# Router gate matmul reworked into column-tiled partial products with a selection matmul, its operands sharing the b2 staging buffer

A Trainium2 kernel in raw Bass, reviewed for correctness before it was run.

## The reference

~~~python
import numpy as np
import jax
import jax.numpy as jnp
def _softmax(x, axis=-1):
    return jax.nn.softmax(x, axis=axis)
def _gelu(x):
    return jax.nn.gelu(x, approximate=True)
def _silu(x):
    return jax.nn.silu(x)
def _sigmoid(x):
    return jax.nn.sigmoid(x)
def _layernorm(x, axis=-1, eps=1e-05):
    m = jnp.mean(x, axis=axis, keepdims=True)
    v = jnp.var(x, axis=axis, keepdims=True)
    return (x - m) / jnp.sqrt(v + eps)
def _scatter_add(tgt, idx, src, axis=0):
    return tgt.at[idx].add(src)
def _segment_sum(src, seg, n):
    return jax.ops.segment_sum(src, seg, n)
kernel_name = 'mk_pixart_resid_d1_seqx_r4_c5c29e'
def setup_inputs(seed: int=0):
    np.random.seed(seed)
    _w = jnp.asarray
    def _rec_inputs():
        import jax
        import jax.numpy as jnp
        _rk = jax.random.key(seed)
        x = -0.0002928 + 1 * jax.random.normal(jax.random.fold_in(_rk, 1), (8, 256, 512), jnp.float32)
        _lenS = 256 - jax.random.randint(jax.random.fold_in(_rk, 7), (8,), 0, max(1, 256 // 4) + 1, jnp.int32)
        _lenS2 = 256 - jax.random.randint(jax.random.fold_in(_rk, 8), (8,), 0, max(1, 256 // 4) + 1, jnp.int32)
        _ctx_2048P = jax.random.normal(jax.random.fold_in(_rk, 11), (8, 16, 512), jnp.float32)
        _ctx_2048c = jax.random.dirichlet(jax.random.fold_in(_rk, 511), 0.3 * jnp.ones((16,), jnp.float32), (8, 256))
        _ctx_2048t = jnp.einsum('bsk,bkd->bsd', _ctx_2048c, _ctx_2048P)
        _ctx_2048t = _ctx_2048t * jax.lax.rsqrt(jnp.mean(jnp.square(_ctx_2048t)) + 1e-12) * 0.953939
        ctx_2048 = -1.39393e-06 + 0.999914 * (_ctx_2048t + 0.3 * jax.random.normal(jax.random.fold_in(_rk, 611), (8, 256, 512), jnp.float32))
        itok_B_779_1933 = jax.random.randint(jax.random.fold_in(_rk, 12), (8,), 779, 1934, jnp.int32)
        return (x, ctx_2048, itok_B_779_1933)
    x, ctx_2048, itok_B_779_1933 = _rec_inputs()
    def _L0_xcond_setup():
        import jax, jax.numpy as jnp
        import numpy as np
        NUM_HEADS = 8
        HEAD_DIM = 64
        AVG_K_LENGTH = 20
        SCALE = 1.0 / (HEAD_DIM ** 0.5 * float(np.log(AVG_K_LENGTH)))
        key = jax.random.key(seed)
        k1, k2, k3, k4 = jax.random.split(key, 4)
        B, HD, LQ, LK = (4, NUM_HEADS * HEAD_DIM, 512, 512)
        q = jax.random.normal(k1, (B, HD, LQ), dtype=jnp.float32)
        k = jax.random.normal(k2, (B, HD, LK), dtype=jnp.float32)
        v = jax.random.normal(k3, (B, HD, LK), dtype=jnp.float32)
        k_length = jax.random.randint(k4, (B,), 128, LK + 1, dtype=jnp.int32)
        return {'q': q, 'k': k, 'v': v, 'k_length': k_length}
    _L0_xcond_all = _L0_xcond_setup()
    _L0_xcond_in = {k: v for k, v in _L0_xcond_all.items() if k in ()}
    del _L0_xcond_all
    def _L0_ffn_setup():
        import jax, jax.numpy as jnp
        import numpy as np
        from jax import lax
        DIM = 512
        E = 8
        K = 2
        RANK = 32
        CAP_FACTOR = 1.25
        def gelu(x):
            return jax.nn.gelu(x, approximate=False)
        def _moe_forward(x, gate_w, w1, b1, w2, b2, wd, wu, sw1, sb1, sw2, sb2, swd, swu):
            B, S, D = x.shape
            T = B * S
            cap = max(1, int(T * CAP_FACTOR / E))
            xt = x.reshape(T, D)
            logits = xt @ gate_w
            probs_full = jax.nn.softmax(logits, axis=-1)
            top_p, top_i = lax.top_k(probs_full, K)
            out = jnp.zeros_like(xt)
            for k in range(K):
                e = top_i[:, k]
                w = top_p[:, k]
                onehot = jax.nn.one_hot(e, E, dtype=jnp.int32)
                pos_all = jnp.cumsum(onehot, axis=0) - 1
                pos = jnp.take_along_axis(pos_all, e[:, None], axis=1)[:, 0]
                keep = pos < cap
                pos_c = jnp.where(keep, pos, cap)
                buf = jnp.zeros((E, cap, D), x.dtype).at[e, pos_c].set(xt * keep[:, None].astype(x.dtype), mode='drop')
                h = gelu(jnp.einsum('ecd,edf->ecf', buf, w1) + b1[:, None, :])
                y = jnp.einsum('ecf,efd->ecd', h, w2) + b2[:, None, :]
                a = jnp.einsum('ecr,erd->ecd', gelu(jnp.einsum('ecd,edr->ecr', buf, wd)), wu)
                y = y + a
                tok = y[e, jnp.minimum(pos_c, cap - 1)]
                out = out + tok * keep[:, None].astype(x.dtype) * w[:, None]
            sh = gelu(xt @ sw1 + sb1) @ sw2 + sb2
            sh = sh + gelu(xt @ swd) @ swu
            out = out + 0.2 * sh
            return out.reshape(B, S, D)
        key = jax.random.key(seed)
        ks = jax.random.split(key, 16)
        s = 0.02
        d, h = (DIM, 4 * DIM)
        inp = {'x': jax.random.normal(ks[0], (4, 512, d), dtype=jnp.float32), 'gate_w': jax.random.normal(ks[1], (d, E), dtype=jnp.float32) * s, 'w1': jax.random.normal(ks[2], (E, d, h), dtype=jnp.float32) * s, 'b1': jnp.zeros((E, h), dtype=jnp.float32), 'w2': jax.random.normal(ks[3], (E, h, d), dtype=jnp.float32) * s, 'b2': jnp.zeros((E, d), dtype=jnp.float32), 'wd': jax.random.normal(ks[4], (E, d, RANK), dtype=jnp.float32) * s, 'wu': jax.random.normal(ks[5], (E, RANK, d), dtype=jnp.float32) * s, 'sw1': jax.random.normal(ks[6], (d, h), dtype=jnp.float32) * s, 'sb1': jnp.zeros((h,), dtype=jnp.float32), 'sw2': jax.random.normal(ks[7], (h, d), dtype=jnp.float32) * s, 'sb2': jnp.zeros((d,), dtype=jnp.float32), 'swd': jax.random.normal(ks[8], (d, RANK), dtype=jnp.float32) * s, 'swu': jax.random.normal(ks[9], (RANK, d), dtype=jnp.float32) * s}
        return inp
    _L0_ffn_all = _L0_ffn_setup()
    _L0_ffn_in = {k: v for k, v in _L0_ffn_all.items() if k in ('gate_w', 'w1', 'b1', 'w2', 'b2', 'wd', 'wu', 'sw1', 'sb1', 'sw2', 'sb2', 'swd', 'swu')}
    del _L0_ffn_all
    return {'x': x, 'ctx_2048': ctx_2048, 'itok_B_779_1933': itok_B_779_1933, 'L0_ffn_gate_w': _L0_ffn_in['gate_w'], 'L0_ffn_w1': _L0_ffn_in['w1'], 'L0_ffn_b1': _L0_ffn_in['b1'], 'L0_ffn_w2': _L0_ffn_in['w2'], 'L0_ffn_b2': _L0_ffn_in['b2'], 'L0_ffn_wd': _L0_ffn_in['wd'], 'L0_ffn_wu': _L0_ffn_in['wu'], 'L0_ffn_sw1': _L0_ffn_in['sw1'], 'L0_ffn_sb1': _L0_ffn_in['sb1'], 'L0_ffn_sw2': _L0_ffn_in['sw2'], 'L0_ffn_sb2': _L0_ffn_in['sb2'], 'L0_ffn_swd': _L0_ffn_in['swd'], 'L0_ffn_swu': _L0_ffn_in['swu']}
def reference(x, ctx_2048, itok_B_779_1933, L0_ffn_gate_w, L0_ffn_w1, L0_ffn_b1, L0_ffn_w2, L0_ffn_b2, L0_ffn_wd, L0_ffn_wu, L0_ffn_sw1, L0_ffn_sb1, L0_ffn_sw2, L0_ffn_sb2, L0_ffn_swd, L0_ffn_swu):
    import jax
    import jax.numpy as jnp
    def _L0_xcond_ref(q, k, v, k_length):
        import jax, jax.numpy as jnp
        import numpy as np
        NUM_HEADS = 8
        HEAD_DIM = 64
        AVG_K_LENGTH = 20
        SCALE = 1.0 / (HEAD_DIM ** 0.5 * float(np.log(AVG_K_LENGTH)))
        b, hd, lq = q.shape
        lk = k.shape[-1]
        d = hd // NUM_HEADS
        qh = q.reshape(b, NUM_HEADS, d, lq)
        kh = k.reshape(b, NUM_HEADS, d, lk)
        vh = v.reshape(b, NUM_HEADS, d, lk)
        s = SCALE * jnp.log(k_length.astype(jnp.float32))[:, None, None, None]
        attn = jnp.einsum('bhdq,bhdk->bhqk', qh, kh)
        attn = jax.nn.softmax(s * attn, axis=-1)
        out = jnp.einsum('bhqk,bhdk->bhdq', attn, vh)
        return out.reshape(b, hd, lq)
    def _L0_ffn_ref(x, gate_w, w1, b1, w2, b2, wd, wu, sw1, sb1, sw2, sb2, swd, swu):
        import jax, jax.numpy as jnp
        import numpy as np
        from jax import lax
        DIM = 512
        E = 8
        K = 2
        RANK = 32
        CAP_FACTOR = 1.25
        def gelu(x):
            return jax.nn.gelu(x, approximate=False)
        def _moe_forward(x, gate_w, w1, b1, w2, b2, wd, wu, sw1, sb1, sw2, sb2, swd, swu):
            B, S, D = x.shape
            T = B * S
            cap = max(1, int(T * CAP_FACTOR / E))
            xt = x.reshape(T, D)
            logits = xt @ gate_w
            probs_full = jax.nn.softmax(logits, axis=-1)
            top_p, top_i = lax.top_k(probs_full, K)
            out = jnp.zeros_like(xt)
            for k in range(K):
                e = top_i[:, k]
                w = top_p[:, k]
                onehot = jax.nn.one_hot(e, E, dtype=jnp.int32)
                pos_all = jnp.cumsum(onehot, axis=0) - 1
                pos = jnp.take_along_axis(pos_all, e[:, None], axis=1)[:, 0]
                keep = pos < cap
                pos_c = jnp.where(keep, pos, cap)
                buf = jnp.zeros((E, cap, D), x.dtype).at[e, pos_c].set(xt * keep[:, None].astype(x.dtype), mode='drop')
                h = gelu(jnp.einsum('ecd,edf->ecf', buf, w1) + b1[:, None, :])
                y = jnp.einsum('ecf,efd->ecd', h, w2) + b2[:, None, :]
                a = jnp.einsum('ecr,erd->ecd', gelu(jnp.einsum('ecd,edr->ecr', buf, wd)), wu)
                y = y + a
                tok = y[e, jnp.minimum(pos_c, cap - 1)]
                out = out + tok * keep[:, None].astype(x.dtype) * w[:, None]
            sh = gelu(xt @ sw1 + sb1) @ sw2 + sb2
            sh = sh + gelu(xt @ swd) @ swu
            out = out + 0.2 * sh
            return out.reshape(B, S, D)
        return _moe_forward(x, gate_w, w1, b1, w2, b2, wd, wu, sw1, sb1, sw2, sb2, swd, swu)
    x = x + _L0_xcond_ref(_layernorm(x, axis=-1), ctx_2048, ctx_2048, itok_B_779_1933)
    x = x + _L0_ffn_ref(_layernorm(x, axis=-1), L0_ffn_gate_w, L0_ffn_w1, L0_ffn_b1, L0_ffn_w2, L0_ffn_b2, L0_ffn_wd, L0_ffn_wu, L0_ffn_sw1, L0_ffn_sb1, L0_ffn_sw2, L0_ffn_sb2, L0_ffn_swd, L0_ffn_swu)
    return x
_drawn_inputs = setup_inputs
def setup_inputs(seed=0):
    import zlib
    import numpy as np
    out = dict(_drawn_inputs(seed))
    spreads = {'L0_ffn_b1': (0.0, 0.734),
     'L0_ffn_b2': (0.0, 0.387),
     'L0_ffn_sb1': (0.0, 0.8),
     'L0_ffn_sb2': (0.0, 0.545)}
    factors = {'L0_ffn_wd': 8.0, 'L0_ffn_wu': 8.0, 'L0_ffn_swd': 8.0, 'L0_ffn_swu': 8.0}
    for name, (base, spread) in spreads.items():
        noise = np.random.default_rng([zlib.crc32(name.encode()), seed]).standard_normal(out[name].shape)
        drawn = base * np.exp(spread * noise) if base else spread * noise
        out[name] = jnp.asarray(drawn.astype(out[name].dtype))
    for name, factor in factors.items():
        out[name] = (out[name] * factor).astype(out[name].dtype)
    return out
~~~

## The kernel before

This version passed the check below.

Parts that the change does not touch are left out, as marked.

~~~python
from contextlib import ExitStack
import concourse.bass as bass
from concourse import mybir
import itertools
import numpy as np
F32 = mybir.dt.float32
BF16 = mybir.dt.bfloat16
I32 = mybir.dt.int32
ALU = mybir.AluOpType
ACT = mybir.ActivationFunctionType
X_AXIS = mybir.AxisListType.X
P = 128
B, C, L = 8, 256, 512
T, D = B * C, L
HEADS, HD = 8, 32
GROUPS = T // P
GH = P // HD
QT = L // P
UNITS = GH * QT
SCALE = 1.0 / (64 ** 0.5 * float(np.log(20)))
EPS = 1e-5
E, TOPK, RANK = 8, 2, 32
F = 4 * D
CAP = int(T * 1.25 / E)
SLOTS = TOPK * CAP
CH = SLOTS // P
KB, FB = D // P, F // P
PASS = 256
FIRST = [0, *range(1, GROUPS, PASS // P), GROUPS]
PASSES = len(FIRST) - 1
DROPPED = 1 << 14
STACK = 6
WIDE = RANK * 3
RANK_TILES = P // RANK
RANK_COLS = SLOTS // RANK_TILES
NX, NS = 4, 4
NPH = 8
NST = 3
WINDOWS = GROUPS // 2
SUMMED = [2, *range(4, GROUPS)]
EARLY = 8
LATE = 8
PREP = 3
ONES = 3
PARTS = [0, 10, 14, GROUPS]
MOST = max(b - a for a, b in zip(PARTS, PARTS[1:]))
ROWS = T + SLOTS
# ... lines 48 to 54 left out
def work_order():
# ... lines 56 to 58 left out
    def prepare(g, pause=4):
        for name, gaps in (("stats", 1), ("aggr", 1), ("rstd", pause), ("norm", 1), ("x_hi", 2), ("x_lo", 1), ("c_lo", 1), ("bounce", 1)):
            add(name, g)
            for _ in range(gaps):
                yield
    def value_step(g, t):
        for k in (1,) if g in SUMMED else range(2):
            add("values", g, t, k)
    def average(g):
        for k in range(3):
            add("den", g, k)
            yield
        add("attn", g)
        yield
        add("resid", g)
        yield
    def norm2(g):
        for name, gaps in (("stats2", 1), ("aggr2", 1), ("rstd2", 4), ("norm2", 1)):
            add(name, g)
            for _ in range(gaps):
                yield
    def rows2(g):
        for name in ("x2_hi", "x2_lo"):
            add(name, g)
            yield
    def tokens(g):
        last = g == GROUPS - 1
        for _ in range(2 if last else 3):
            yield
        add("turn", g)
        for _ in range(3):
            yield
        add("gate", g)
        yield
        if last:
            add("logit", g)
            yield
            add("xt_lo", g)
        else:
            add("xt_lo", g)
            yield
            add("logit", g)
    def max_rows(g):
        add("rows", g)
        for h in range(GH):
            yield
            add("row", g, h)
    def scores(first, last):
        for n in range(first, last):
            g, i = divmod(n, UNITS)
            add("score", g, i % GH * QT + i // GH if g == 0 else i)
            yield
    def shared_up(p):
        add("rank", p)
        yield
        for fb in range(FB):
            add("up", p, fb)
            yield
    def shared_down(p, c):
        for fb in range(FB):
            add("down", p, c, fb)
            if fb == FB - 1:
                add("y", p, c)
            yield
    def route(part):
        for k in range(19 + PARTS[part + 1] - PARTS[part]):
            add("route", part, k)
            yield
        for _ in range((4, 12, 24)[part]):
            yield
        add("place", part)
        for k in range(10):
            add("slot", part, k)
            yield
    def scatter(part):
        for g in range(PARTS[part], PARTS[part + 1]):
            for k in range(TOPK):
                add("scatter", g, k)
                for _ in range(1 if part == len(PARTS) - 2 else 2):
                    yield
    def one_of(streams, n=1):
        for _ in range(n):
# ... lines 141 to 271 left out
    QUARTERS = (4, 8, 13, 18, 23, 28)
# ... lines 273 to 387 left out
def build(nc, x, ctx_in, itok, gate_w, w1, b1, w2, b2, wd, wu, sw1, sb1, sw2, sb2, swd, swu, out):
    stack = ExitStack()
    with stack:
        def sb(name, shape, dt):
            return stack.enter_context(nc.sbuf_tensor(name, shape, dt))
        def sem(name):
            return stack.enter_context(nc.semaphore(name))
        mm, tr = nc.tensor.matmul, nc.tensor.transpose
        dv, ac, gp = nc.vector, nc.scalar, nc.gpsimd
        x_rows = x.rearrange("b c l -> (b c) l")
        ctx_rows = ctx_in.rearrange("b c l -> (b c) l")
        parts_dram = nc.dram_tensor("split_parts", [2, 4, P, L], BF16, kind="Internal").ap()
        xn_rows = nc.dram_tensor("normed_rows", [ROWS, 2 * D], BF16, kind="Internal").ap()
        table = nc.dram_tensor("slot_table", [E * SLOTS, 2], I32, kind="Internal").ap()
        w1h, w1l = sb("w1h", [P, KB, F], BF16), sb("w1l", [P, KB, F], BF16)
        w2h, w2l = sb("w2h", [P, FB, D], BF16), sb("w2l", [P, FB, D], BF16)
        wdf = sb("wdf", [P, KB, RANK], F32)
        wdh, wdl = sb("wdh", [P, KB, WIDE], BF16), sb("wdl", [P, KB, WIDE], BF16)
        wuf, wus = sb("wuf", [WIDE, D], F32), sb("wus", [P, D], BF16)
        hidden = sb("hidden", [P, 2 * FB * SLOTS], BF16)
        hh, hl = (hidden[:, k * FB * SLOTS:(k + 1) * FB * SLOTS].rearrange("p (f n) -> p f n", n=SLOTS) for k in range(2))
        hf = [sb(f"hf{i}", [P, SLOTS], F32) for i in range(2)]
        low = [sb(f"low{i}", [P, SLOTS], BF16) for i in range(2)]
        lowf = sb("lowf", [WIDE, SLOTS], F32)
        yout = [sb(f"yout{i}", [P, D], F32) for i in range(3)]
        ident = sb("ident", [P, P], F32)
        identb = sb("identb", [P, P], BF16)
        before = sb("before", [P, P], BF16)
        ones = sb("ones", [P, P], BF16)
        ones_f = sb("ones_f", [P, HD], F32)
        half, zero = sb("half", [P, 1], F32), sb("zero", [P, 1], F32)
        b1rows, b1cols = sb("b1rows", [P, P], F32), sb("b1cols", [P, E * FB], F32)
        sb1rows, sb1cols = sb("sb1rows", [FB, P], F32), sb("sb1cols", [P, FB], F32)
        b2f = sb("b2f", [E + 1, D], F32)
        b2parts = sb("b2parts", [E + 1, 3, D], BF16)
        gate = sb("gate", [P, KB, E], F32)
        logits = sb("logits", [P, GROUPS, E], F32)
        slots = sb("slots", [P, E, CH, 2], I32)
        counts, late_count = sb("counts", [1, TOPK * E], I32), sb("late_count", [1, 1], I32)
        base = nc.sbuf_base
        offset = [base + (-base) % 64]
        limit = nc.sbuf_usable_end
        def at(name, shape, dt, size):
            n = size
            for s in shape[1:]:
                n *= s
            t = nc.alloc_sbuf_tensor_at(name, shape, dt, offset=offset[0])
            offset[0] += n + (-n) % 64
            if offset[0] > limit:
                raise ValueError(f"{name} ends at {offset[0]}, {limit} is the limit")
            return t
        xt_stage = nc.alloc_sbuf_tensor_at("xt_stage", [P, 2048], F32, offset=offset[0])
        xth = [at(f"xth{i}", [P, KB, PASS], BF16, 2) for i in range(2)]
        xtl = [at(f"xtl{i}", [P, KB, PASS], BF16, 2) for i in range(2)]
        gathered_start = offset[0]
        xin = [at(f"xin{i}", [P, L], F32, 4) for i in range(NX)]
        cin = [at(f"cin{i}", [P, L], F32, 4) for i in range(2)]
        xn = at("xn", [P, L], F32, 4)
        routing_start = offset[0]
        QS, KS = zip(*[[at(f"{n}{i}", [P, GH, L], BF16, 2) for n in ("QS", "KS")] for i in range(NS)])
        VT = [at(f"VT{i}", [P, L], F32, 4) for i in range(2)]
# ... lines 449 to 458 left out
        MS = at("MS", [P, UNITS, HD], BF16, 2)
# ... lines 460 to 494 left out
        PB = stack.enter_context(nc.psum_tensor("banks", [P, 8, 512], F32))
        def bank(i):
            return PB[:, i, :]
        s_pool = sem("s_pool")
        s_dve = sem("s_dve")
        s_act = sem("s_act")
        s_fills = sem("s_fills")
        s_scale = sem("s_scale")
        s_b2 = sem("s_b2")
        s_bias, s_biasc = sem("s_bias"), sem("s_biasc")
        s_small = sem("s_small")
        s_x = [sem(f"s_xin{i}") for i in range(NX)]
        s_c = [sem(f"s_cin{i}") for i in range(2)]
        s_eps, s_rstd, s_eps2, s_rstd2 = (sem(n) for n in ("s_eps", "s_rstd", "s_eps2", "s_rstd2"))
        s_norm, s_xhi, s_xth = sem("s_norm"), sem("s_xhi"), sem("s_xth")
        s_xlo, s_clo, s_khi = sem("s_xlo"), sem("s_clo"), sem("s_khi")
        s_parts, s_first_parts = sem("s_parts"), [sem(f"s_first_parts{i}") for i in range(2)]
        s_stack = [sem(f"s_stack{i}") for i in range(NS)]
        s_vt, s_vtc = sem("s_vt"), sem("s_vtc")
        s_score, s_max, s_ms, s_rows, s_row = (sem(n) for n in ("s_score", "s_max", "s_ms", "s_rows", "s_row"))
        s_st, s_exp = sem("s_st"), sem("s_exp")
        s_sum, s_ones = sem("s_sum"), sem("s_ones")
        s_pv, s_den, s_attn, s_out = (sem(n) for n in ("s_pv", "s_den", "s_attn", "s_out"))
        s_x1st = [sem(f"s_x1st{i}") for i in range(NX)]
        s_x2, s_x2r = sem("s_x2"), sem("s_x2r")
        s_x2st = [sem(f"s_x2st{i}") for i in range(2)]
        s_x2t, s_x2tc, s_gate, s_logit, s_xt = (sem(n) for n in ("s_x2t", "s_x2tc", "s_gate", "s_logit", "s_xt"))
        s_rank, s_low, s_up, s_gelu, s_rgelu = (sem(n) for n in ("s_rank", "s_low", "s_up", "s_gelu", "s_rgelu"))
        s_hha, s_hl = sem("s_hha"), sem("s_hl")
        s_down, s_y = sem("s_down"), sem("s_y")
        s_yst = [sem(f"s_yst{i}") for i in range(3)]
        s_last = sem("s_last")
        s_hstage = [sem(f"s_hstage{i}") for i in range(8)]
        s_stage = [sem(f"s_stage{i}") for i in range(NST)]
        s_whi, s_wlo, s_wlog = sem("s_whi"), sem("s_wlo"), sem("s_wlog")
        s_wd, s_wdc, s_wu, s_wuc, s_rankb = (sem(n) for n in ("s_wd", "s_wdc", "s_wu", "s_wuc", "s_rankb"))
        s_iota, s_fill, s_zero, s_spare = sem("s_iota"), sem("s_fill"), sem("s_zero"), sem("s_spare")
        s_rsub, s_rexp, s_counted, s_place, s_chosen, s_entry = (
            sem(n) for n in ("s_rsub", "s_rexp", "s_counted", "s_place", "s_chosen", "s_entry"))
        s_counts = sem("s_counts")
        s_scatter, s_table, s_others = sem("s_scatter"), sem("s_table"), sem("s_others")
        s_gather = [sem(f"s_gather{c}") for c in range(CH)]
        s_turned = sem("s_turned")
        s_ytc, s_yt = sem("s_ytc"), sem("s_yt")
        CONSTANTS, FILLS = 9, NS + 3
        plan = work_order()
        nth, kinds = {}, {}
        for unit in plan:
            kinds[unit[0]] = kinds.get(unit[0], 0) + 1
            nth[unit] = kinds[unit[0]]
        score_bank, score_before, in_bank, taken = {}, {}, {}, [0, 0]
        for unit in plan:
# ... lines 547 to 602 left out
        def sync_program(sp):
# ... lines 604 to 609 left out
            for unit in plan:
                kind = unit[0]
                if kind == "load":
                    g = unit[1]
                    rows = slice(P * g, P * g + P)
                    if g >= NX:
                        sp.wait_ge(s_x2, g - NX + 1)
                        sp.wait_ge(s_x1st[g % NX], 16 * (g // NX))
                    dma(xin[g % NX][:, :], x_rows[rows, :]).then_inc(s_x[g % NX], 16)
                elif kind == "c_load":
                    g = unit[1]
                    rows = slice(P * g, P * g + P)
                    if g >= 2:
                        sp.wait_ge(s_clo, g - 1)
                        sp.wait_ge(s_khi, g - 1)
                        sp.wait_ge(s_vt, g - 1)
                    dma(cin[g % 2][:, :], ctx_rows[rows, :]).then_inc(s_c[g % 2], 16)
                elif kind == "small":
                    dma(scale_i[:, :], itok.rearrange("(a b) -> a b", a=1).partition_broadcast(P).rearrange("p a b -> p (a b)")).then_inc(s_small, 16)
                    dma(gate[:, :, :], gate_w.rearrange("(k p) e -> p k e", p=P)).then_inc(s_small, 16)
                    dma(b1rows[:, :], b1.rearrange("e (c p) -> (e c) p", p=P)).then_inc(s_small, 16)
                    dma(sb1rows[:, :], sb1.rearrange("(c p) -> c p", p=P)).then_inc(s_small, 16)
                    dma(b2f[0:E, :], b2).then_inc(s_small, 16)
                    dma(b2f[E:E + 1, :], sb2.rearrange("(a d) -> a d", a=1)).then_inc(s_small, 16)
                elif kind == "store":
                    g = unit[1]
# ... lines 636 to 668 left out
                elif kind == "rank_load":
                    dma(wdf[:, :, :], swd.rearrange("(k p) r -> p k r", p=P)).then_inc(s_wd, 16)
                    for j in range(3):
                        dma(wuf[j * RANK:(j + 1) * RANK, :], swu).then_inc(s_wu, 16)
                elif kind == "wd" and unit[1] < E:
                    e = unit[1]
                    sp.wait_ge(s_wdc, nth[unit] - 1)
                    dma(wdf[:, :, :], wd[e].rearrange("(k p) r -> p k r", p=P)).then_inc(s_wd, 16)
                elif kind == "wu":
                    e = unit[1]
                    if e == E:
                        sp.wait_ge(s_b2, 1)
                        sp.wait_ge(s_fills, FILLS)
                    else:
                        sp.wait_ge(s_wuc, nth[unit] - 1)
                        sp.wait_ge(s_down, down_no(PASSES - 1) if e == 0 else e_down_no(e - 1, KB - 1))
                        for j in range(3):
                            dma(wuf[j * RANK:(j + 1) * RANK, :], wu[e]).then_inc(s_wu, 16)
                    for j in range(3):
                        dma(wus[96 + j:97 + j, :], b2parts[e:e + 1, j, :]).then_inc(s_rankb, 16)
# ... lines 689 to 700 left out
                elif kind == "spare_rows":
                    sp.wait_ge(s_zero, 1)
                    for c in range(CH):
                        rows = slice(T + c * P, T + c * P + P)
                        dma(xn_rows[rows, :], zrows).then_inc(s_spare, 16)
                        dma(out[rows, :], zrows.bitcast(F32)).then_inc(s_spare, 16)
                elif kind == "first_stages":
                    sp.wait_ge(s_exp, UNITS * (GROUPS - 1))
                    for n in range(NST):
                        load_quarter(n)
                elif kind == "experts":
                    sp.wait_ge(s_pv, GROUPS * QT)
                    sp.wait_ge(s_exp, GROUPS * UNITS)
                    sp.wait_ge(s_logit, GROUPS)
                    sp.wait_ge(s_xt, GROUPS)
                    sp.wait_ge(s_scatter, 16 * GROUPS * TOPK)
# ... lines 717 to 719 left out
                elif kind == "turn_x":
# ... lines 721 to 724 left out
                    for a, turned in enumerate((eth[e % 2], etl[e % 2])):
                        dma(turned[:, :, c * P:c * P + P], xg[:, c, a * D:a * D + D], transpose=True).then_inc(s_turned, 16)
                elif kind == "e_split":
                    j = unit[1]
# ... lines 729 to 744 left out
        def pool_program(pool):
            gp.memset(ident[:, :], 0.0).then_inc(s_pool, 1)
            pool.wait_ge(s_pool, 1)
            gp.affine_select(out=ident[:, :], in_=ident[:, :], compare_op=ALU.not_equal, fill=1.0,
                             base=0, pattern=[[-1, P]], channel_multiplier=1).then_inc(s_pool, 1)
            pool.wait_ge(s_pool, 2)
            gp.tensor_copy(identb[:, :], ident[:, :]).then_inc(s_pool, 1)
            gp.memset(before[:, :], 0.0).then_inc(s_pool, 1)
            pool.wait_ge(s_pool, 4)
            gp.affine_select(out=before[:, :], in_=before[:, :], compare_op=ALU.is_ge, fill=1.0,
                             base=0, pattern=[[-1, P]], channel_multiplier=1).then_inc(s_pool, 1)
            gp.memset(ones[:, :], 1.0).then_inc(s_pool, 1)
            gp.memset(ones_f[:, :], 1.0).then_inc(s_pool, 1)
            gp.memset(half[:, :], -0.5).then_inc(s_pool, 1)
            gp.memset(MS[:, :, :], 0.0).then_inc(s_pool, 1)
            pool.wait_ge(s_pool, CONSTANTS)
            stores = 0
            for unit in plan:
                kind = unit[0]
                if kind == "rstd":
                    g = unit[1]
                    pool.wait_ge(s_eps, g + 1)
                    gp.tensor_tensor(mv[:, 0, 3:4], mv[:, 0, 2:3], half[:, :], ALU.pow).then_inc(s_rstd, 1)
                elif kind == "rstd2":
                    g = unit[1]
                    pool.wait_ge(s_eps2, g + 1)
                    gp.tensor_tensor(mv[:, 1, 3:4], mv[:, 1, 2:3], half[:, :], ALU.pow).then_inc(s_rstd2, 1)
                elif kind == "fills":
                    if unit[1] == 0:
                        pool.wait_ge(s_clo, 2)
                    else:
                        pool.wait_ge(s_wlog, lows_by_fills)
                    for i in range(2 * unit[1], 2 * unit[1] + 2):
                        gp.memset(KS[i][96:P, :, :], 1.0).then_inc(s_fills, 1)
                        pool.wait_ge(s_fills, i + 1)
                    if unit[1] == 0:
                        continue
                    gp.memset(wus[96:P, :], 0.0).then_inc(s_fills, 1)
                    pool.wait_ge(s_fills, NS + 1)
                    for i in range(2):
                        gp.memset(low[i][96:P, :], 1.0).then_inc(s_fills, 1)
                        pool.wait_ge(s_fills, NS + 2 + i)
                elif kind == "w_lo":
                    _, n, a = unit
                    q = n % 4
                    dst_hi, dst_lo = (w1h, w1l) if n < 4 else (w2h, w2l)
                    cols = (slice(None), slice(q * 512, q * 512 + 512)) if n < 4 else (slice(q * 4, q * 4 + 4), slice(None))
                    pool.wait_ge(s_whi, n + 1)
                    if n >= 4:
                        pool.wait_ge(s_wlog, 12 if n < 6 else 16)
                    whole, hi, lo = (hstage[n].rearrange("p (a w) -> p a w", w=512), dst_hi[:, cols[0], cols[1]],
                                     dst_lo[:, cols[0], cols[1]])
                    gp.tensor_tensor(lo[:, a], whole[:, a], hi[:, a], ALU.subtract).then_inc(s_wlog, 1)
                elif kind == "y":
                    _, p, c = unit
                    g = FIRST[p] + c
                    pool.wait_ge(s_y, g + 1)
                    pool.wait_ge(s_x1st[g % NX], 16 * (g // NX + 1))
                    gp.dma_start(out[P * g:P * g + P, :], yout[g % 3][:, :], accum_op=ALU.add).then_inc(s_yst[g % 3], 16)
                    stores += 1
                elif kind == "start_routing":
                    gp.iota(rank_of_e[:, :], pattern=[[-1, E]], base=E, channel_multiplier=0,
                            allow_small_or_imprecise_dtypes=True).then_inc(s_iota, 1)
                    gp.iota(first_slot[:, :], pattern=[[SLOTS, E]], base=0, channel_multiplier=0,
                            allow_small_or_imprecise_dtypes=True).then_inc(s_iota, 1)
                    gp.memset(empty[:, :, 1], 0).then_inc(s_iota, 1)
                    gp.iota(empty[:, :, 0].rearrange("p (e c) -> p e c", c=CH), pattern=[[0, E], [P, CH]], base=T,
                            channel_multiplier=1).then_inc(s_iota, 1)
                    for k in range(TOPK):
                        gp.iota(entry[:, :, k, 0], pattern=[[P, GROUPS]], base=0, channel_multiplier=1).then_inc(s_iota, 1)
                elif kind == "spare_rows":
                    pool.wait_ge(s_khi, GROUPS - 1)
                    pool.wait_ge(s_clo, GROUPS - 1)
                    pool.wait_ge(s_vtc, GROUPS - 1)
                    gp.memset(zrows, 0.0).then_inc(s_zero, 1)
                elif kind == "scatter":
                    _, g, k = unit
# ... lines 822 to 830 left out
                elif kind == "gather":
# ... lines 832 to 845 left out
                    for c in range(CH):
                        gp.indirect_dma_start(out=xg[:, c, :], out_offset=None, in_=xn_rows,
                                              in_offset=bass.IndirectOffsetOnAxis(ap=slots[:, e, c, 0:1], axis=0),
                                              bounds_check=ROWS - 1, oob_is_err=True).then_inc(s_gather[c], 16)
                elif kind == "e_y":
                    _, e, c = unit
# ... lines 852 to 860 left out
        def act_program(act):
            act.wait_ge(s_pool, CONSTANTS)
            for unit in plan:
# ... lines 864 to 905 left out
                elif kind == "turn":
                    g = unit[1]
                    act.wait_ge(s_x2t, g + 1)
                    if g:
                        act.wait_ge(s_xt, g)
                        act.wait_ge(s_gate, g)
                    ac.activation(x2t[:, :, :].rearrange("p k t -> p (k t)"), bank(turn_bank[g]), ACT.Copy).then_inc(s_x2tc, 1)
                elif kind == "gate":
                    g = unit[1]
# ... lines 915 to 918 left out
                    if p >= 2:
                        act.wait_ge(s_up, up_no(p - 2, FB - 1))
                    ac.activation(xth[p % 2][:, :, col:col + P], x2t[:, :, :], ACT.Copy).then_inc(s_xth, 1)
                elif kind == "w_split":
                    n = unit[1]
# ... lines 924 to 1028 left out
        def dve_program(dve):
# ... lines 1030 to 1035 left out
            for unit in plan:
# ... lines 1037 to 1080 left out
                elif kind == "fills" and unit[1] == 0:
                    dve.wait_ge(s_small, 96)
                    dv.tensor_copy(scale_f[:, :], scale_i[:, :]).then_inc(s_scale, 1)
                elif kind == "scales":
# ... lines 1085 to 1089 left out
                elif kind == "b2_parts":
# ... lines 1091 to 1095 left out
                    dve.wait_ge(s_dve, chain)
                    dv.tensor_tensor(b2parts[:, 2, :], b2f[:, :], b2parts[:, 1, :], ALU.subtract).then_inc(s_b2, 1)
                elif kind == "score":
                    _, g, i = unit
# ... lines 1100 to 1152 left out
                    if g >= 2:
                        dve.wait_ge(s_x2t, g - 1)
                    dv.tensor_scalar(x2s[g % 2][:, :], xin[g % NX][:, :], mv[:, 1, 0:1], mv[:, 1, 3:4],
                                     ALU.subtract, ALU.mult).then_inc(s_x2, 1)
                elif kind == "x2_hi":
                    g = unit[1]
                    dve.wait_ge(s_x2, g + 1)
                    if g >= 2:
                        dve.wait_ge(s_x2st[g % 2], 16 * (g // 2))
                    link(dv.tensor_copy(x2r[g % 2][:, 0, :], x2s[g % 2][:, :]))
                    mark_x2 = chain
                elif kind == "x2_lo":
                    g = unit[1]
                    dve.wait_ge(s_dve, mark_x2)
                    dv.tensor_tensor(x2r[g % 2][:, 1, :], x2s[g % 2][:, :], x2r[g % 2][:, 0, :], ALU.subtract).then_inc(s_x2r, 1)
                elif kind == "xt_lo":
                    g = unit[1]
                    p, col = pass_of(g)
                    dve.wait_ge(s_x2tc, g + 1)
                    dve.wait_ge(s_xth, g + 1)
                    dv.tensor_tensor(xtl[p % 2][:, :, col:col + P], x2t[:, :, :], xth[p % 2][:, :, col:col + P],
                                     ALU.subtract).then_inc(s_xt, 1)
                elif kind == "logit":
                    g = unit[1]
                    dve.wait_ge(s_gate, g + 1)
                    dv.tensor_copy(logits[:, g, :], bank(turn_bank[g])[:, 0:E]).then_inc(s_logit, 1)
                elif kind == "wd":
                    e, n = unit[1], nth[unit]
                    dve.wait_ge(s_wd, 16 * n)
                    if e < E:
                        dve.wait_ge(s_rank, PASSES + e)
                    copies = 3 if e == E else 1
                    for j in range(copies):
                        link(dv.tensor_copy(wdh[:, :, j * RANK:(j + 1) * RANK], wdf[:, :, :]))
                    dve.wait_ge(s_dve, chain)
                    for j in range(copies):
                        issued = dv.tensor_tensor(wdl[:, :, j * RANK:(j + 1) * RANK], wdf[:, :, :],
                                                  wdh[:, :, j * RANK:(j + 1) * RANK], ALU.subtract)
                        if j == copies - 1:
                            issued.then_inc(s_wdc, 1)
                elif kind == "wu":
                    e, n = unit[1], nth[unit]
                    dve.wait_ge(s_wu, 48 * n)
                    if e < E:
                        dve.wait_ge(s_down, down_no(PASSES - 1) if e == 0 else e_down_no(e - 1, KB - 1))
                    link(dv.tensor_copy(wus[0:WIDE, :], wuf[:, :]))
                    dve.wait_ge(s_dve, chain)
                    dv.tensor_tensor(wus[64:96, :], wuf[64:96, :], wus[64:96, :], ALU.subtract).then_inc(s_wuc, 1)
                elif kind in ("rank", "e_rank"):
                    m = unit[1] if kind == "rank" else PASSES + unit[1]
# ... lines 1203 to 1212 left out
                    else:
                        link(dv.tensor_copy(o[0:RANK, :], lowf[0:RANK, :]))
                        link(dv.tensor_copy(o[2 * RANK:3 * RANK, :], lowf[0:RANK, :]))
                        dve.wait_ge(s_dve, chain)
                        dv.tensor_tensor(o[RANK:2 * RANK, :], lowf[0:RANK, :], o[0:RANK, :], ALU.subtract).then_inc(s_low, 1)
                elif kind == "up":
                    _, p, fb = unit
# ... lines 1220 to 1251 left out
                elif kind in ("route", "slot"):
# ... lines 1253 to 1260 left out
                    if kind == "route":
                        if k == 0:
                            dve.wait_ge(s_iota, 6)
                            dve.wait_ge(s_logit, last)
                            link(dv.tensor_reduce(red[:, gs], logits[:, gs, :], X_AXIS, ALU.max))
                        elif k == 1:
                            dve.wait_ge(s_dve, chain)
                            dv.tensor_tensor(some, logits[:, gs, :], wide(red), ALU.subtract).then_inc(s_rsub, 1)
                        elif k == 3:
                            dve.wait_ge(s_rexp, part + 1)
# ... lines 1271 to 1344 left out
        def pe_program(pe):
# ... lines 1346 to 1350 left out
            def shared_bank(unit):
# ... lines 1352 to 1363 left out
                elif was[0] == "turn":
                    pe.wait_ge(s_logit, was[1] + 1)
                else:
                    pe.wait_ge(s_y, FIRST[was[1]] + was[2] + 1)
# ... lines 1368 to 1379 left out
            for unit in plan:
                kind = unit[0]
                if kind == "fills" and unit[1] == 0:
                    pe.wait_ge(s_small, 96)
                    tr(bank(5)[:, 0:P], b1rows[:, :], ident[:, :])
                    tr(bank(5)[:, P:P + FB], sb1rows[:, :], ident[0:FB, 0:FB]).then_inc(s_bias, 1)
                elif kind == "turn_v":
                    g = unit[1]
# ... lines 1388 to 1395 left out
                elif kind == "score":
# ... lines 1397 to 1419 left out
                    else:
                        mm(bank(score_bank[unit]), QS[s][0:96, h, t * P:t * P + P], KS[s][0:96, h, :],
                           start=True, stop=True).then_inc(s_score, 1)
                elif kind == "rows":
                    g = unit[1]
# ... lines 1425 to 1437 left out
                elif kind == "exp":
# ... lines 1439 to 1450 left out
                    else:
                        pe.wait_ge(s_exp, nth[was])
                    mm(bank(score_bank[unit]), KS[s][:, h, t * P:t * P + P], QS[s][:, h, :], start=True, stop=True).then_inc(s_st, 1)
                elif kind == "values":
                    _, g, t, k = unit
                    n0 = g * UNITS + t * GH
                    b_out, b_sum = (2, 3) if g % 2 else (4, 5)
                    if k == 0 or g in SUMMED:
                        pe.wait_ge(s_exp, n0 + GH)
                        if t == 0:
# ... lines 1461 to 1464 left out
                            elif g % 2 == 0:
                                pe.wait_ge(s_logit, g)
                            if g == GROUPS - 1:
                                pe.wait_ge(s_chosen, 2)
                    for h in range(GH):
                        cols = slice(HD * h, HD * h + HD)
                        issued = mm(bank(b_out if k else b_sum)[cols, :],
                                    VT[g % 2][:, t * P + HD * h:t * P + HD * h + HD] if k else ones_f[:, :],
                                    prob[(n0 + h) % NPH], start=t == 0, stop=t == QT - 1)
                    if k == 1:
                        issued.then_inc(s_pv, 1)
                elif kind == "ones":
                    g = unit[1]
                    pe.wait_ge(s_sum, sum_no(g, QT - 1, 1))
                    for h in range(GH):
                        issued = mm(bank(3 if g % 2 else 5)[HD * h:HD * h + HD, :], ones_f[:, :], prob_sum[:, h * L:h * L + L],
                                    start=True, stop=True)
                    issued.then_inc(s_ones, 1)
                elif kind == "turn":
                    g = unit[1]
                    pe.wait_ge(s_x2, g + 1)
                    b = turn_bank[g]
                    if g and g % 2 == 0:
                        shared_bank(unit)
                    elif g == 1:
                        pe.wait_ge(s_logit, 1)
                    elif g % 2 and g + 1 < GROUPS:
                        pe.wait_ge(s_max, nth["score", g + 1, EARLY - 1])
                    elif g:
                        pe.wait_ge(s_den, g)
                    for k in range(KB):
                        issued = tr(bank(b)[:, k * P:k * P + P], x2s[g % 2][:, k * P:k * P + P], ident[:, :])
                    issued.then_inc(s_x2t, 1)
                elif kind == "gate":
                    g = unit[1]
                    b = turn_bank[g]
                    pe.wait_ge(s_x2tc, g + 1)
                    pe.wait_ge(s_small, 96)
                    for k in range(KB):
                        issued = mm(bank(b)[:, 0:E], x2t[:, k, :], gate[:, k, :], start=k == 0, stop=k == KB - 1)
                    issued.then_inc(s_gate, 1)
                elif kind == "rank":
                    p = unit[1]
                    pe.wait_ge(s_xt, FIRST[p + 1])
                    w = P * len(groups_of(p))
                    pe.wait_ge(s_wdc, 1)
                    b = shared_bank(unit)
                    n = 0
                    for weights, data in ((wdh, xth[p % 2]), (wdh, xtl[p % 2]), (wdl, xth[p % 2])):
                        for kb in range(KB):
                            n += 1
                            issued = mm(bank(b)[0:WIDE, 0:w], weights[:, kb, :], data[:, kb, 0:w], start=n == 1, stop=n == 3 * KB)
                    issued.then_inc(s_rank, 1)
                elif kind == "up":
                    _, p, fb = unit
                    if p == 0 and fb == 0:
                        pe.wait_ge(s_whi, 4)
                        pe.wait_ge(s_wlog, 16)
                    b = shared_bank(unit)
                    f0 = fb * P
                    w = P * len(groups_of(p))
                    n = 0
                    for weights, data in ((w1h, xth[p % 2]), (w1h, xtl[p % 2]), (w1l, xth[p % 2])):
                        for kb in range(KB):
                            n += 1
                            issued = mm(bank(b)[:, 0:w], weights[:, kb, f0:f0 + P], data[:, kb, 0:w], start=n == 1, stop=n == 3 * KB)
                    issued.then_inc(s_up, 1)
                elif kind == "down":
                    _, p, c, fb = unit
                    cols = slice(c * P, c * P + P)
                    if fb == 0:
                        b_down = shared_bank(unit[:3])
                        pe.wait_ge(s_low, p + 1)
                        if p == 0 and c == 0:
# ... lines 1539 to 1541 left out
                            pe.wait_ge(s_wlog, 32)
                        mm(bank(b_down), low[p % 2][:, cols], wus[:, :], start=True, stop=False)
                    if c == 0:
                        pe.wait_ge(s_hl, up_no(p, fb))
# ... lines 1546 to 1550 left out
                elif kind == "place":
# ... lines 1552 to 1560 left out
                    if part == 2:
                        pe.wait_ge(s_logit, GROUPS)
                        totals = bank(5)[:, P:P + TOPK * E]
                        mm(totals, ones[:, :], earlier[:, GROUPS - 1, :], start=True, stop=False)
                        mm(totals, ones[:, :], onehotb[:, GROUPS - 1, :], start=False, stop=True)
                    mm(bank(b)[:, 0:n_all], before[:, :], onehotb[:, first:last, :].rearrange("p g k -> p (g k)"), start=True, stop=False)
                    mm(bank(b)[:, 0:n_all], ones[:, :], earlier[:, first:last, :].rearrange("p g k -> p (g k)"),
                       start=False, stop=True).then_inc(s_place, 1)
                elif kind == "experts":
                    pe.wait_ge(s_pv, GROUPS * QT)
                    pe.wait_ge(s_exp, GROUPS * UNITS)
                    pe.wait_ge(s_logit, GROUPS)
                    pe.wait_ge(s_chosen, 3)
                    pe.wait_ge(s_counts, 2)
# ... lines 1575 to 1678 left out
_INPUTS = ["x", "ctx_2048", "itok_B_779_1933", "L0_ffn_gate_w", "L0_ffn_w1", "L0_ffn_b1", "L0_ffn_w2", "L0_ffn_b2",
           "L0_ffn_wd", "L0_ffn_wu", "L0_ffn_sw1", "L0_ffn_sb1", "L0_ffn_sw2", "L0_ffn_sb2", "L0_ffn_swd", "L0_ffn_swu"]
def kernel(**inputs):
# ... lines 1682 to 1685 left out
    for name in _INPUTS:
        a = np.ascontiguousarray(inputs[name])
        arrays[f"in_{name}"] = a
        args.append(nc.dram_tensor(f"in_{name}", a.shape, mybir.dt.from_np(a.dtype), kind="ExternalInput").ap())
    out = nc.dram_tensor("out_rows", (ROWS, D), F32, kind="ExternalOutput").ap()
# ... lines 1691 to 1694 left out
~~~

## The change

The gate used to run four accumulating fp32 matmuls per token group, each with a full 128-column stationary load of `x2t` for only eight output columns. The new code makes the padded gate weights stationary: each of the four contraction blocks fills its own 32-column strip of the array. DVE copies the [128, 128] partials out of PSUM, and one matmul with a 0/1 `pick` matrix sums the four blocks and returns logits with tokens on partitions. The new operands live in the storage of `b2f`, which is free once its bf16 parts have been made.

~~~diff
--- before.py
+++ after.py
@@ -90,13 +90,21 @@
             yield
         add("gate", g)
         yield
         if last:
+            add("partial", g)
+            yield
+            add("pick", g)
+            yield
             add("logit", g)
             yield
             add("xt_lo", g)
         else:
+            add("partial", g)
             add("xt_lo", g)
+            yield
+            yield
+            add("pick", g)
             yield
             add("logit", g)
     def max_rows(g):
         add("rows", g)
@@ -417,9 +425,12 @@
         ones_f = sb("ones_f", [P, HD], F32)
         half, zero = sb("half", [P, 1], F32), sb("zero", [P, 1], F32)
         b1rows, b1cols = sb("b1rows", [P, P], F32), sb("b1cols", [P, E * FB], F32)
         sb1rows, sb1cols = sb("sb1rows", [FB, P], F32), sb("sb1cols", [P, FB], F32)
-        b2f = sb("b2f", [E + 1, D], F32)
+        b2_gate = sb("b2_gate", [P, D], F32)
+        b2f = b2_gate[0:E + 1, :]
+        gate_wide = b2_gate[:, 0:P].rearrange("p (k r) -> p k r", r=RANK)
+        partials, pick = b2_gate[:, P:2 * P], b2_gate[:, 2 * P:2 * P + E]
         b2parts = sb("b2parts", [E + 1, 3, D], BF16)
         gate = sb("gate", [P, KB, E], F32)
         logits = sb("logits", [P, GROUPS, E], F32)
         slots = sb("slots", [P, E, CH, 2], I32)
@@ -518,8 +529,9 @@
         s_x1st = [sem(f"s_x1st{i}") for i in range(NX)]
         s_x2, s_x2r = sem("s_x2"), sem("s_x2r")
         s_x2st = [sem(f"s_x2st{i}") for i in range(2)]
         s_x2t, s_x2tc, s_gate, s_logit, s_xt = (sem(n) for n in ("s_x2t", "s_x2tc", "s_gate", "s_logit", "s_xt"))
+        s_widened, s_partial, s_picked = sem("s_widened"), sem("s_partial"), sem("s_picked")
         s_rank, s_low, s_up, s_gelu, s_rgelu = (sem(n) for n in ("s_rank", "s_low", "s_up", "s_gelu", "s_rgelu"))
         s_hha, s_hl = sem("s_hha"), sem("s_hl")
         s_down, s_y = sem("s_down"), sem("s_y")
         s_yst = [sem(f"s_yst{i}") for i in range(3)]
@@ -783,8 +795,17 @@
                     pool.wait_ge(s_fills, NS + 1)
                     for i in range(2):
                         gp.memset(low[i][96:P, :], 1.0).then_inc(s_fills, 1)
                         pool.wait_ge(s_fills, NS + 2 + i)
+                elif kind == "b2_parts":
+                    pool.wait_ge(s_b2, 1)
+                    gp.memset(gate_wide, 0.0).then_inc(s_widened, 1)
+                    for k in range(KB):
+                        rows = slice(RANK * k, RANK * k + RANK)
+                        gp.tensor_copy(pick[rows, :], ident[rows, RANK * k:RANK * k + E]).then_inc(s_widened, 1)
+                    pool.wait_ge(s_widened, 1)
+                    pool.wait_ge(s_small, 96)
+                    gp.tensor_copy(gate_wide[:, :, 0:E], gate[:, :, :]).then_inc(s_widened, 1)
                 elif kind == "w_lo":
                     _, n, a = unit
                     q = n % 4
                     dst_hi, dst_lo = (w1h, w1l) if n < 4 else (w2h, w2l)
@@ -1173,10 +1194,16 @@
                     dv.tensor_tensor(xtl[p % 2][:, :, col:col + P], x2t[:, :, :], xth[p % 2][:, :, col:col + P],
                                      ALU.subtract).then_inc(s_xt, 1)
                 elif kind == "logit":
                     g = unit[1]
+                    dve.wait_ge(s_picked, g + 1)
+                    dv.tensor_copy(logits[:, g, :], bank(turn_bank[g])[:, P:P + E]).then_inc(s_logit, 1)
+                elif kind == "partial":
+                    g = unit[1]
                     dve.wait_ge(s_gate, g + 1)
-                    dv.tensor_copy(logits[:, g, :], bank(turn_bank[g])[:, 0:E]).then_inc(s_logit, 1)
+                    if g:
+                        dve.wait_ge(s_picked, g)
+                    dv.tensor_copy(partials, bank(turn_bank[g])[:, 0:P]).then_inc(s_partial, 1)
                 elif kind == "wd":
                     e, n = unit[1], nth[unit]
                     dve.wait_ge(s_wd, 16 * n)
                     if e < E:
@@ -1498,12 +1525,16 @@
                 elif kind == "gate":
                     g = unit[1]
                     b = turn_bank[g]
                     pe.wait_ge(s_x2tc, g + 1)
-                    pe.wait_ge(s_small, 96)
+                    pe.wait_ge(s_widened, KB + 2)
                     for k in range(KB):
-                        issued = mm(bank(b)[:, 0:E], x2t[:, k, :], gate[:, k, :], start=k == 0, stop=k == KB - 1)
+                        issued = mm(bank(b)[RANK * k:RANK * k + RANK, 0:P], gate_wide[:, k, :], x2t[:, k, :], start=True, stop=True)
                     issued.then_inc(s_gate, 1)
+                elif kind == "pick":
+                    g = unit[1]
+                    pe.wait_ge(s_partial, g + 1)
+                    mm(bank(turn_bank[g])[:, P:P + E], partials, pick, start=True, stop=True).then_inc(s_picked, 1)
                 elif kind == "rank":
                     p = unit[1]
                     pe.wait_ge(s_xt, FIRST[p + 1])
                     w = P * len(groups_of(p))
~~~

## The check

The check is the build for the chip, then a run in the instruction-level simulator with its race detector on. The run must end, and the outputs must be finite and agree with the reference within bounds. The ways it can end:

A. it passes
B. a data race: two accesses to the same memory (SBUF, PSUM or DRAM) that nothing orders, a PSUM bank conflict among them
C. a semaphore race: a wait that different increments can meet, or an increment or clear that is not ordered with a wait and can change what the wait sees
D. deadlock or hang: instructions wait on each other for ever, whether the build finds the cycle, the simulator stops, or the run times out
E. NaN or inf turns up in an output or on the way
F. wrong values: finite, but they differ from the reference by more than the check allows
G. a read of memory that was never written or still holds another tile's data, or an access out of bounds
H. the build refuses the kernel: no space, an operand or instruction that the hardware rules do not allow, or a check of the builder such as low-precision accumulation
I. the chip stops the program with an error

## The review, before the run

**Algebra and layout.** Gate block k writes `bank(b)[RANK * k:RANK * k + RANK, 0:P]`, so row 32k+r holds block k's product for padded expert r. `pick[32k+r, e]` is copied from `ident[32k+r, 32k+e]`, which is 1 only when r = e. `mm(..., partials, pick)` therefore gives token-by-expert sums over the four blocks. The 24 padding columns per block are zeroed, so all 128 rows of `partials` are written and finite. Everything is fp32, and multiplying by 1.0 changes only the order of summation. Safe.

**Matmul rules.** The output strips start at partitions 0, 32, 64 and 96, with 32 stationary columns. The existing `ones` and `values` units already do this with `ones_f`. Each strip has `start=True, stop=True`, so no accumulation group stays open. `pick` starts a new group in the same bank only after `pe.wait_ge(s_partial, g + 1)`, when the partials have been read. Safe.

**Shared storage.** `b2_gate` is [P, D] fp32, which costs the same 2048 bytes per partition as `b2f` did.
- Columns 0:128 hold `gate_wide`, 128:256 `partials`, and 256:264 `pick`. They do not overlap.
- The final visible read of `b2f` increments `s_b2`, and Pool waits for it before its first write.
- `partials` is first written after `s_gate`, which follows `s_widened` and so `s_b2`.
- Later bias loads read `b2parts`, not `b2f`.

**`s_widened`.** The memset adds 1, the four `pick` copies add 4, and the gate copy adds 1. That is 6, and PE waits for `KB + 2` = 6. Pool's `wait_ge(s_widened, 1)` is meant for the memset, the first of five increments from one in-order queue. `s_wlog` is already waited on at intermediate values in the same way. Removing PE's `s_small` wait is harmless because Pool waits for 96 before it reads `gate`.

**Per-group counts, 16 groups.** `s_gate`, `s_partial`, `s_picked` and `s_logit` each rise once per group, and the waits in `partial`, `pick` and `logit` for the same group's increment ask for g+1. Reuse of `partials` is guarded by `dve.wait_ge(s_picked, g)`. Reuse of `x2t` is still guarded by `s_gate`, since the gate matmuls remain its PE readers. The visible handovers of the turn bank wait on `s_logit`, which now comes after both DVE reads. PE and DVE alternate in the bank under semaphores, so there is no bank conflict.

**Plan order, the least trusted place.** `logit` used to need only `gate` from PE. Now it needs `pick`, a PE unit three steps after `gate` (two in the last group).
- Any PE unit that waits for group g's `s_logit` and falls between `gate` and `pick` would block PE ahead of the instruction that releases it.
- The candidates include `values` of an even group, `pe.wait_ge(s_logit, g)`, and `shared_bank` after a turn, `pe.wait_ge(s_logit, was[1] + 1)`.
- For non-last groups `logit` moves two steps later; for the last group it also moves two steps. A `route` unit at k = 0 placed before it would make DVE wait on itself.
- The interleaving code is not shown. The old plan already kept `gate` ahead of these users, and the chain gate, partial, pick, logit is itself in order. `turn` 1 comes a whole group after `tokens(0)`.

**Early placement of `b2_parts`.** It must precede the first `gate` in the plan. Otherwise PE waits on `s_widened`, Pool on `s_b2`, and DVE on `s_gate` in `partial`. Its branch follows `scales` and precedes `score` in the DVE program, and its inputs are the initial small loads. That points to the prologue but does not prove it.

No local fault shows. The remaining risk is a cycle in the unseen plan, or a bank handover that relied on where `logit` used to stand.

A 66%, B 5%, C 2%, D 18%, E 1%, F 3%, G 1%, H 3%, I 1%.

Forecast: A

## The result

The version failed with a data race.

~~~text
RaceCondition: Serialization hazard (Pool instruction with Q7 core 2 reading SBUF partitions 32-47 then Pool instruction with Q7 core 0 reading SBUF partitions 32-47): the earlier instruction is Pool instruction #37 and engine Pool is only synchronized with Pool instructions through #31 when the current instruction issues; two Q7 cores both reading, or both writing, the same 16 SBUF partitions at the same time can corrupt data and hang the Pool engine (seen on trn2 hardware). Make the Pool engine wait for the earlier instruction's completion before it issues the current one.
Earlier instruction:
I-991 :  PL TensorTensor wait:S[s_wlog]>=12 out=[dt.bfloat16@w2l_set+512:[[8192, 128], [1, 512]]] in=[dt.float32@xt_stage_49_set+512:[[2048, 128], [1, 512]], dt.bfloat16@w2h_set+512:[[8192, 128], [1, 512]]] op=AluOpType.subtract  update:S[s_wlog]++1
Current instruction:
I-995 :  PL TensorCopy out=[dt.float32@b2_gate_set+16640:[[512, 32], [1, 8]]] in=[dt.float32@ident_set+4128:[[128, 32], [1, 8]]]  update:S[s_widened]++1
~~~

## The repair

A later version passed the same check. Against the failing version:

~~~diff
--- before.py
+++ after.py
@@ -793,22 +793,21 @@
                         continue
                     gp.memset(wus[96:P, :], 0.0).then_inc(s_fills, 1)
                     pool.wait_ge(s_fills, NS + 1)
                     for i in range(2):
                         gp.memset(low[i][96:P, :], 1.0).then_inc(s_fills, 1)
                         pool.wait_ge(s_fills, NS + 2 + i)
                 elif kind == "b2_parts":
                     pool.wait_ge(s_b2, 1)
                     gp.memset(gate_wide, 0.0).then_inc(s_widened, 1)
-                    for k in range(KB):
-                        rows = slice(RANK * k, RANK * k + RANK)
-                        gp.tensor_copy(pick[rows, :], ident[rows, RANK * k:RANK * k + E]).then_inc(s_widened, 1)
-                    pool.wait_ge(s_widened, 1)
+                    for k in range(1, KB):
+                        gp.tensor_tensor(pick, pick if k > 1 else ident[:, 0:E], ident[:, RANK * k:RANK * k + E], ALU.add).then_inc(s_widened, 1)
+                        pool.wait_ge(s_widened, k + 1)
                     pool.wait_ge(s_small, 96)
                     gp.tensor_copy(gate_wide[:, :, 0:E], gate[:, :, :]).then_inc(s_widened, 1)
                 elif kind == "w_lo":
                     _, n, a = unit
                     q = n % 4
                     dst_hi, dst_lo = (w1h, w1l) if n < 4 else (w2h, w2l)
                     cols = (slice(None), slice(q * 512, q * 512 + 512)) if n < 4 else (slice(q * 4, q * 4 + 4), slice(None))
                     pool.wait_ge(s_whi, n + 1)
                     if n >= 4:
@@ -1520,19 +1519,19 @@
                     elif g:
                         pe.wait_ge(s_den, g)
                     for k in range(KB):
                         issued = tr(bank(b)[:, k * P:k * P + P], x2s[g % 2][:, k * P:k * P + P], ident[:, :])
                     issued.then_inc(s_x2t, 1)
                 elif kind == "gate":
                     g = unit[1]
                     b = turn_bank[g]
                     pe.wait_ge(s_x2tc, g + 1)
-                    pe.wait_ge(s_widened, KB + 2)
+                    pe.wait_ge(s_widened, KB + 1)
                     for k in range(KB):
                         issued = mm(bank(b)[RANK * k:RANK * k + RANK, 0:P], gate_wide[:, k, :], x2t[:, k, :], start=True, stop=True)
                     issued.then_inc(s_gate, 1)
                 elif kind == "pick":
                     g = unit[1]
                     pe.wait_ge(s_partial, g + 1)
                     mm(bank(turn_bank[g])[:, P:P + E], partials, pick, start=True, stop=True).then_inc(s_picked, 1)
                 elif kind == "rank":
                     p = unit[1]
~~~

## Which parts matter

Each of these was run through the same check:

- only the part of the repair at lines 802 to 805 (from `for k in range(KB):`) of the failing version: deadlocked ("DeadlockException: Deadlock detected! / simulate(): machine quiescent with 44 timeline(s) still parked — deadlock: /   core 0 I-1060: parked on SemWait { wait: SyncWait { sync_type: semaphore, id: 115, ant_name: Some("s_eps"), wait_mode: sem_ge_imm, wait_value: Some(5), wait_reg: None }, receive_overhead_ns: 35 }")
- only the part of the repair at lines 1529 to 1529 (from `pe.wait_ge(s_widened, KB + 2)`) of the failing version: failed with a data race, as before

## Why

**The fault.** The new Pool branch builds `pick` with four copies on 32-partition slices:

`rows = slice(RANK * k, RANK * k + RANK)`
`gp.tensor_copy(pick[rows, :], ident[rows, RANK * k:RANK * k + E]).then_inc(s_widened, 1)`

The copies for k = 1, 2, 3 start at partitions 32, 64 and 96. The tool names Q7 core 0 as the reader of partitions 32-47 in such a copy. The cores are therefore counted from the instruction's first partition. An ordinary Pool instruction over 128 partitions starts at 0 and gives partitions 32-47 to core 2. Two cores may then be on the same 16 partitions at once, unless Pool waits for the earlier instruction to complete.

**The two instructions.** The current one writes `b2_gate` at offset 16640 = 32·512 + 256, which is row 32, column `2 * P`. It reads `ident` at 4128 = 32·128 + 32. Both give k = 1. The k = 0 copy starts at partition 0, where cores and partitions agree with a full-width instruction.

The earlier one, I-991, is the `w_lo` subtract with n = 4 and a = 1. Offset 512 in `w2l` is row 1 of the first quarter. It reads all 128 partitions.

The two share no operand: one reads `xt_stage_49` and `w2h`, the other `ident`. The hazard is over partitions and cores, not bytes.

**Why nothing orders them.** The branch's one wait before the copies is `pool.wait_ge(s_b2, 1)`, on a semaphore that a DVE instruction increments. `pool.wait_ge(s_widened, 1)` comes after all four copies. The tool says Pool is synchronized through #31, and I-991 is #37. Issue order on the Pool queue does not count as completion.

By the same reasoning the `gate_wide` memset, which writes all 128 partitions just before, should conflict with the later copies' writes. The message does not report that pair.

**The repair.** The loop becomes three adds over all 128 partitions: `gp.tensor_tensor(pick, pick if k > 1 else ident[:, 0:E], ident[:, RANK * k:RANK * k + E], ALU.add)`. At row 32j + r, `ident[32j+r, 32k+e]` is 1 only for j = k and r = e. The sum over k is the same selection matrix. Every Pool instruction of the branch now starts at partition 0, so each core stays on its own partitions. This cures the fault rather than silencing the check.

The waits `pool.wait_ge(s_widened, k + 1)` order the in-place adds, and they also cover the memset. Whether the adds would pass without them was not run.

**The PE line.** The branch now makes 1 + 3 + 1 = 5 increments instead of 6, so `KB + 2` must become `KB + 1`. It is bookkeeping, but necessary.
- With the Pool part alone the run deadlocked. Pool's branch ends with the fifth increment, while PE's first `gate` waits for a sixth that no line makes.
- The printed wait, `s_eps` at 5, matches Pool's `rstd` wait for g = 4. It is best read as a consequence of PE standing still; the links between are not printed.
- With the PE line alone the race remained.

**Not settled.** The evidence does not show how many further pairs the checker would have reported. It also does not show whether waiting for all earlier Pool instructions, with the sliced copies kept, would have been enough (not run).

## On a chip

The tool message says that two Q7 cores reading, or writing, the same 16 partitions at once "can corrupt data and hang the Pool engine (seen on trn2 hardware)", so the fault is real on a chip and not only a checker's objection. The Trainium skill's GPSIMD Engine Reference supports one half of the mechanism: consecutive Pool instructions are not a barrier between the cores, and a read of partitions another core wrote was measured stale. It gives core k partitions 16k to 16k+15; that the cores shift with an instruction's first partition rests on the tool message. Whether this kernel's timing would bring the two reads together on a chip is not shown.

## The review in hindsight

The review gave B 5% and forecast A. The step nearest to the fault is under `s_widened`: "the first of five increments from one in-order queue." It treated Pool's queue as if order of issue settled everything between Pool instructions, and for the new Pool instructions it checked counts and byte overlaps. It never asked which Q7 cores serve a copy that starts at partition 32.

The printed code carried the warning. The existing Pool instructions that are printed with a partition slice, such as `gp.memset(KS[i][96:P, :, :], 1.0)`, are each followed by a wait on their own increment, `pool.wait_ge(s_fills, i + 1)`. The second batch is preceded by `pool.wait_ge(s_wlog, lows_by_fills)`, a wait on increments that Pool's own `w_lo` makes. The review cited waits on `s_wlog` as a precedent for intermediate values and did not ask why Pool waits for itself. Beside those lines, the `pick` loop has sliced start partitions and no Pool-completion wait before or between its copies. It also follows a full-width memset directly, which could be seen without the left-out plan.

The place it named as least trusted, plan order, was not where the run failed. Its algebra, its `s_widened` total of 6 and its account of the shared storage are contradicted by no run.

## What to carry to other kernels

When a change adds a GpSimd instruction on a partition slice that does not start at 0, check which Q7 core serves each 16 partitions and compare with the Pool instructions before and after it. Rewriting the work to cover all 128 partitions from partition 0 avoids the mismatch with neighbours that also start at partition 0; a sliced neighbour still has to be checked, and data dependences still need their own waits. When such a rewrite changes the number of increments, recount every wait on that semaphore: here the Pool part of the repair, run without the new count, deadlocked.
